# A change to a kernel

A Trainium2 kernel in raw Bass. Each change is traced through the code before it is run; then its result is given, and at the end why.

## The inputs

From the reference program:

~~~python
kernel_name = 'mk_gnn_ffn_d1_gnn_r16_0338d9'
~~~

The reference program's inputs, by name, type and shape:

~~~text
x: float32 [625, 768]
src: int32 [20000]
dst: int32 [20000]
L0_gnn_W1: float32 [768, 1024]
L0_gnn_a_src1: float32 [4, 256]
L0_gnn_a_dst1: float32 [4, 256]
L0_gnn_b1: float32 [1024]
L0_gnn_g1: float32 [1024]
L0_gnn_be1: float32 [1024]
L0_gnn_Wr1: float32 [768, 1024]
L0_gnn_br1: float32 [1024]
L0_gnn_W2: float32 [1024, 768]
L0_gnn_a_src2: float32 [1, 768]
L0_gnn_a_dst2: float32 [1, 768]
L0_gnn_b2: float32 [768]
L0_gnn_g2: float32 [768]
L0_gnn_be2: float32 [768]
L0_gnn_Wr2: float32 [1024, 768]
L0_gnn_br2: float32 [768]
L0_ffn_ln1_g: float32 [768]
L0_ffn_ln1_b: float32 [768]
L0_ffn_ln2_g: float32 [768]
L0_ffn_ln2_b: float32 [768]
L0_ffn_Wq: float32 [12, 768, 64]
L0_ffn_Wk: float32 [12, 768, 64]
L0_ffn_Wv: float32 [12, 768, 64]
L0_ffn_Wp: float32 [768, 768]
L0_ffn_bp: float32 [768]
L0_ffn_Wg: float32 [768, 8]
L0_ffn_W1: float32 [8, 768, 3072]
L0_ffn_b1: float32 [8, 3072]
L0_ffn_W2: float32 [8, 3072, 768]
L0_ffn_b2: float32 [8, 768]
~~~

## The kernel

This version passes the check below. Parts that the changes do not touch are left out, as marked.

~~~python
from contextlib import ExitStack
import concourse.bass as bass
from concourse import mybir
F32, F16, I32, U32 = mybir.dt.float32, mybir.dt.float16, mybir.dt.int32, mybir.dt.uint32
ACT = mybir.ActivationFunctionType
ALU = mybir.AluOpType
AX_X = mybir.AxisListType.X
BIG = 1e30
BANK = 512
SLOT = 2 * BANK
SLOTS = 4
EARLY_RES2 = 2
# ... lines 13 to 16 left out
def item_plan(T, HEADS, FH, FC):
# ... lines 18 to 53 left out
    plan += [(("OT", t), "D") for t in range(T)]
    for t in range(T + 3):
        if t < T:
            plan.append((("proj", t), "D"))
        if 2 <= t < T + 2:
            plan.append((("h2T", t - 2), "A"))
        if t >= 3:
            plan.append((("gate", t - 3), "A"))
    plan += [(("rank",), "D"), (("ids0",), "D"), (("ids",), "D")]
    return plan
def gnn_moe_kernel(nc, x, src, dst, g_W1, g_as1, g_ad1, g_b1, g_g1, g_be1, g_Wr1, g_br1, g_W2, g_as2, g_ad2,
                   g_b2, g_g2, g_be2, g_Wr2, g_br2, ln1_g, ln1_b, ln2_g, ln2_b, Wq, Wk, Wv, Wp, bp, Wg,
                   W1, b1, W2, b2, out):
    N, D = x.shape
    NE = src.shape[0]
    P = 125
    T = N // P
    HEADS, HID = g_as1.shape
    HC = HEADS * HID
    FH, _, HS = Wq.shape
    E, _, DF = W1.shape
    KD, KH = D // 128, HC // 128
# ... lines 76 to 85 left out
    NB = T + E - 1
# ... lines 87 to 96 left out
    with ExitStack() as ctx:
        def sem(name):
            return ctx.enter_context(nc.semaphore(name))
# ... lines 100 to 103 left out
        psum = ctx.enter_context(nc.psum_tensor("psum", [128, SLOTS * SLOT], F32))
        def A(slot, at, n, parts=128):
            return area[0:parts, slot * SW + at:slot * SW + at + n]
        def v3(ap, a):
            return ap.rearrange("p (a b) -> p a b", a=a)
        T_ = low[:, 0:TW]
        X_ = low[0:P, TW:TW + XW]
# ... lines 111 to 113 left out
        h1T = [v3(T_[:, q * KH * (N + 1) // 2:(q + 1) * KH * (N + 1) // 2].bitcast(F16), KH) for q in range(2)]
        tok = v3(X_, T)
# ... lines 116 to 120 left out
        def parts(slot, n):
            return [A(slot, q * n // 2, n // 2).bitcast(F16) for q in range(2)]
# ... lines 123 to 127 left out
        oh_src = A(5, 0, AHEAD_G * J * NP // 2, P).bitcast(F16)
        oh_dst = A(5, AHEAD_G * J * NP // 2, AHEAD_G * J * 64, P).bitcast(F16)
        iota16 = A(2, 3556, 313, P).bitcast(F16)
        zero16 = A(2, 3869, BANK // 2).bitcast(F16)
# ... lines 132 to 139 left out
        distance = A(2, 4125, NP // 2, P).bitcast(F16)
# ... lines 141 to 149 left out
        wq_parts = [T_[:, q * KD * D // 2:(q + 1) * KD * D // 2].bitcast(F16) for q in range(2)]
# ... lines 151 to 153 left out
        OT = [v3(T_[:, q * KD * (N + 1) // 2:(q + 1) * KD * (N + 1) // 2].bitcast(F16), KD) for q in range(2)]
        hT = [v3(A(4, q * KD * (N + 1) // 2, KD * (N + 1) // 2).bitcast(F16), KD) for q in range(2)]
        assert KD * (N + 1) <= KD * D and T == 5
        QW, KW = T * 64, FC * NP // 2
# ... lines 158 to 160 left out
        QT = [[v3(q_places[2 * h + part].bitcast(F16), T) for part in range(2)] for h in range(FH)]
        KT = [v3(A(3, part * KW, KW).bitcast(F16), FC) for part in range(2)]
        Vt = [v3(A(2, part * T * D // 2, T * D // 2, P).bitcast(F16), T) for part in range(2)]
        O = v3(A(0, 0, T * D, P), T)
        causal = A(3, 2 * KW, N, P)
        bp_row = A(3, 2 * KW + N, D, P)
# ... lines 167 to 170 left out
        attT = [[v3(A(4, at + part * T * 64, T * 64, P).bitcast(F16), T) for part in range(2)]
                for at in (0, T * 128)]
        n2 = v3(A(5, 0, T * D, P), T)
        h2T = v3(A(4, 0, KD * N), KD)
        b2_rows = A(2, 4096, D, 64 + E)
        b1_rows = A(3, 2 * KW + N + D + P + QW + 1, CW, 112)
        assert 2 * KW + N + D + P + QW + 1 + CW <= SW and E * C == 48
        W1W, W2W = KD * CW // 2, CK * D // 2
        w1_s = [[v3(A(c, q * W1W, W1W).bitcast(F16), KD) for q in range(2)] for c in range(C)]
        w2_s = [[v3(A(c, 2 * W1W + q * W2W, W2W).bitcast(F16), CK) for q in range(2)] for c in range(C)]
# ... lines 181 to 191 left out
        ht = [v3(carve(D // 2).bitcast(F16), KD) for _ in range(2)]
        hid = [carve(CW) for _ in range(2)]
        hidT = [[v3(carve(CW // 2).bitcast(F16), CK) for _ in range(2)] for _ in range(2)]
# ... lines 195 to 225 left out
        wg_s = small(128, KD, E)
# ... lines 227 to 233 left out
        assert at3 + 45 <= SW
        at2 = [5120]
        def scratch(parts, *shape):
            n = shape[0] * (shape[1] if len(shape) == 2 else 1)
            v = A(2, at2[0], n, parts)
            at2[0] += n
            assert at2[0] <= SW
            return v3(v, shape[0]) if len(shape) == 2 else v
        lg, sel, cum = scratch(P, T, E), scratch(P, T, E), scratch(P, T + 1, E)
        tmx, pos_f = scratch(P, T), scratch(P, T)
        iota8, desc8, zero8, least8 = (scratch(P, E) for _ in range(4))
        nblk, nblk_sum, start, active, active_sum, order, base8, junk8 = (scratch(P, E) for _ in range(8))
# ... lines 246 to 252 stand in the diff
        here16 = v3(scratch(P, T * NB // 2).bitcast(F16), T)
        ids_f = scratch(128, NB)
        id16 = scratch(P, (T + 1) // 2).bitcast(F16)[:, 0:T]
        far, spot0 = scratch(P, T), scratch(P, T)
        row_hot, row_hot0 = (v3(A(2, q * T * 64, T * 64, P).bitcast(F16), T) for q in range(2))
        b2_parts = T_[0:112, 3760:3760 + D // 2].bitcast(F16)
        ids_all = T_[:, 3760 + D // 2:3760 + D // 2 + NB + 3].bitcast(U32)
        ids_now, ids_next, ids_first = (T_[:, 3760 + D // 2 + NB + k:3760 + D // 2 + NB + k + 1].bitcast(U32)
                                        for k in (3, 4, 5))
        assert KD * (N + 1) <= 3760 and 3760 + D // 2 + NB + 6 <= 4400
        b1_parts = T_[0:112, 4400:4400 + CW // 2].bitcast(F16)
        b1_pick = T_[0:112, 4400 + CW // 2:4400 + CW // 2 + E * C // 2].bitcast(F16)
# ... lines 265 to 271 left out
        made = sem("made")
# ... lines 273 to 291 left out
        g_high, g_low = sem("g_high"), sem("g_low")
        w_high, w_low = sem("w_high"), sem("w_low")
        h1_high, hT_high, hT_low, OT_high = sem("h1_high"), sem("hT_high"), sem("hT_low"), sem("OT_high")
        inverted = sem("inverted")
        sc_exp, part_high = sem("sc_exp"), sem("part_high")
        y1_ok, routed, n2_out, total_out = sem("y1_ok"), sem("routed"), sem("n2_out"), sem("total_out")
        raw_in = [sem(f"raw_in{q}") for q in range(RING)]
        high_ok, low_ok = sem("high_ok"), sem("low_ok")
        hthi_ok = sem("hthi_ok")
        turned_ok = sem("turned_ok")
        xt_in, xt_used, xtT, ht_ok = sem("xt_in"), sem("xt_used"), sem("xtT"), sem("ht_ok")
        hid_mm, hid_cp, hid_tr, hid_relu, hid_used = (sem(n) for n in ("hid_mm", "hid_cp", "hid_tr", "hid_relu", "hid_used"))
# ... lines 304 to 312 stand in the diff
        def free(pe, name):
            if item[name] >= SLOTS:
                who, n = emptied[item[name] - SLOTS]
                pe.wait_ge(act_emptied if who == "A" else dve_emptied, n)
        def done(eng, name):
            eng.wait_ge(made, item[name] + 1)
        def was_emptied(eng, name):
            who, n = emptied[item[name]]
            eng.wait_ge(act_emptied if who == "A" else dve_emptied, n)
        def tview(name, k, n, parts=128):
            return v3(place(name, k * 128, parts), k)[:, :, 0:n]
        def bcast(row, parts):
# ... lines 325 to 343 left out
        def expert_blocks(eng, convert, converted, first_tokens, block_steps, block_end):
# ... lines 345 to 349 left out
            with eng.Fori(0, blocks) as b:
                e = eng.value_load(tab[0:1, 0, bass.ds(b, 1)], min_val=0, max_val=E - 1)
                a = eng.value_load(tab[0:1, 1, bass.ds(b, 1)], min_val=0, max_val=E - 1)
# ... lines 353 to 372 left out
        def _(sp):
            sp.dma_start(edge_i[:, 0, :], src.rearrange("(g n) -> g n", g=G)).then_inc(edges_in, 16)
            sp.dma_start(edge_i[:, 1, :], dst.rearrange("(g n) -> g n", g=G)).then_inc(edges_in, 16)
            for t in range(T):
                for r0, r1 in ((0, 112), (112, P)):
                    sp.dma_start(tok[r0:r1, t, :], x[t * P + r0:t * P + r1, :]).then_inc(x_in[t], 16)
# ... lines 379 to 387 left out
            sp.dma_start(wg_s[:, :, :], Wg.rearrange("(k p) e -> p k e", p=128)).then_inc(small_in, 16)
# ... lines 389 to 416 left out
            sp.dma_start(bp_row, bcast(bp, P)).then_inc(late_in, 16)
            for p0 in (0, 64):
                sp.dma_start(b2_rows[p0:p0 + E, :], b2).then_inc(late_in, 16)
            for p0, chunks in ((0, C), (E * C, 2), (64, C)):
                for c in range(chunks):
                    sp.dma_start(b1_rows[p0 + c * E:p0 + (c + 1) * E, :], b1[:, c * CW:(c + 1) * CW]).then_inc(late_in, 16)
# ... lines 423 to 446 left out
            sp.wait_ge(routed, 1)
            blocks = sp.value_load(nblocks[0:1, 0:1], min_val=1, max_val=NB)
            with sp.Fori(0, blocks) as b:
                e = sp.value_load(tab[0:1, 0, bass.ds(b + 1, 1)], min_val=0, max_val=E - 1)
                a = sp.value_load(tab[0:1, 1, bass.ds(b + 1, 1)], min_val=0, max_val=E - 1)
# ... lines 452 to 460 left out
        def _(pool):
            n = [0]
            def link(ins):
                n[0] += 1
                ins.then_inc(pstep, 1)
                pool.wait_ge(pstep, n[0])
# ... lines 467 to 482 left out
            def inverse_root(t0, t1):
                norms[0] += 1
                pool.wait_ge(var_ok, norms[0])
                link(pool.tensor_scalar(rstd[:, t0:t1], mv[:, t0:t1, 1], EPS, None, ALU.add))
# ... lines 487 to 503 left out
            link(pool.tensor_tensor(row2["be2"], row2["be2"], row2["br2"], ALU.add))
            def inverse_root_twice(t):
# ... lines 506 to 508 left out
                link(pool.tensor_scalar(once, var, EPS, None, ALU.add))
# ... lines 510 to 512 left out
                link(pool.tensor_scalar(square, square, EPS, None, ALU.add))
                link(pool.tensor_tensor(square, square, half[:, t:t + 1], ALU.pow))
                pool.tensor_tensor(twice, once, square, ALU.mult).then_inc(rstd_ok, 1)
            def shift_x(t):
                pool.wait_ge(x2_in[t], 32)
                pool.tensor_tensor(total[:, t, :], total[:, t, :], row2["be2"], ALU.add).then_inc(epi_b, 1)
# ... lines 519 to 528 left out
                inverse_root_twice(t)
            pool.wait_ge(w_low, 2)
            link(pool.memset(A(5, 0, 19 * QW), 0.0))
            link(pool.memset(A(4, KD * D, 4 * QW), 0.0))
            pool.memset(q_places[-1], 0.0).then_inc(zeroed, 1)
            pool.wait_ge(w_low, 3)
            link(pool.memset(causal, 0.0))
            link(pool.affine_select(out=causal[:, N - P:N], in_=causal[:, N - P:N], compare_op=ALU.is_ge, fill=-BIG,
                                    base=0, pattern=[[-1, P]], channel_multiplier=1))
            pool.wait_ge(hT_low, T)
            link(pool.memset(ones16, 1.0))
            link(pool.memset(before, 1.0))
# ... lines 541 to 546 stand in the diff
            link(pool.iota(token_id, pattern=[[P, T]], base=-NOWHERE, channel_multiplier=1,
                           allow_small_or_imprecise_dtypes=True))
            link(pool.tensor_copy(id16, token_id))
            link(pool.iota(first_rows, pattern=[[BR, NB + 1]], base=0, channel_multiplier=0,
                           allow_small_or_imprecise_dtypes=True))
            link(pool.iota(iota128, pattern=[[1, 128]], base=0, channel_multiplier=0,
                           allow_small_or_imprecise_dtypes=True))
            link(pool.iota(block_no, pattern=[[1, NB]], base=0, channel_multiplier=0, allow_small_or_imprecise_dtypes=True))
            link(pool.iota(iota8, pattern=[[1, E]], base=0, channel_multiplier=0, allow_small_or_imprecise_dtypes=True))
            pool.iota(desc8, pattern=[[-1, E]], base=E, channel_multiplier=0,
                      allow_small_or_imprecise_dtypes=True).then_inc(consts, 1)
            done(pool, ("KT", FC - 1))
# ... lines 559 to 571 left out
            def fetch_tokens(column, copies):
                pool.tensor_copy(ids_next, column).then_inc(ids_copied, 1)
                pool.wait_ge(ids_copied, copies)
                pool.sem_inc(go, 1)
                pool.indirect_dma_start(xt, None, n2_dram, bass.IndirectOffsetOnAxis(ap=ids_next, axis=0),
                                        bounds_check=N - 1, oob_is_err=False).then_inc(xt_in, 16)
            def fetch_rest(column, copies):
                pool.tensor_copy(ids_now, column).then_inc(ids_copied, 1)
                pool.wait_ge(ids_copied, copies)
                pool.sem_inc(go, 1)
                pool.indirect_dma_start(y_o, None, total_dram, bass.IndirectOffsetOnAxis(ap=ids_now, axis=0),
                                        bounds_check=N - 1, oob_is_err=False).then_inc(rest_in, 16)
            def send_rows():
# ... lines 585 to 591 stand in the diff
            pool.wait_ge(routed, 1)
            blocks = pool.value_load(nblocks[0:1, 0:1], min_val=1, max_val=NB)
            pool.wait_ge(total_out, ROWS_OUT)
            pool.wait_ge(ht_ok, 1)
            fetch_tokens(ids_all[:, 2:3], 1)
            with pool.Fori(0, blocks) as b:
                pool.wait_ge(y_cp, b + 1)
                pool.sem_inc(go, 1)
                send_rows()
                pool.wait_ge(y_out, b * 16 + 16)
                pool.sem_inc(go, 1)
                fetch_rest(ids_all[:, bass.ds(b + 1, 1)], b * 2 + 2)
                pool.wait_ge(ht_ok, b + 2)
                pool.sem_inc(go, 1)
# ... lines 606 to 608 left out
            pool.sem_inc(go, 1)
            send_rows()
            pool.wait_ge(y_out, blocks * 16 + 16)
            pool.sem_inc(go, 1)
            pool.wait_ge(xt_in, blocks * 16 + 32)
            pool.sem_inc(go, 1)
        @block.scalar
        def _(act):
# ... lines 617 to 631 left out
            for d in range(T):
# ... lines 633 to 636 left out
                act.sem_inc(distance_ok[d], 1)
                act.sem_inc(src_act_ready[d], 1)
                with act.Fori(0, groups) as i:
# ... lines 640 to 643 left out
                    act.sem_inc(act_turn, 1)
# ... lines 645 to 647 left out
                copy(("xl1", d), xl1[:, d, :], place(("xl1", d), HC, P))
# ... lines 649 to 656 left out
            def xl2_copy(t):
                done(act, ("xl2", t))
                emptied_by(("xl2", t), act.activation(xl2[:, t, :], place(("xl2", t), D, P), ACT.Copy, scale=1.0 / SCALE_UP))
# ... lines 660 to 665 left out
            for layer, heads in ((1, HEADS), (2, 1)):
# ... lines 667 to 678 left out
                for i in range(n + 2):
# ... lines 680 to 684 left out
                    def source_row(h):
                        copy(("src_row", layer, h), src_row[h % 2], place(("src_row", layer, h), N, P))
                    if i < n:
# ... lines 688 to 690 left out
                        if t == 0:
                            was_emptied(act, ("src_row", layer, h))
# ... lines 693 to 701 left out
                    if layer == 1 and i == 2:
                        copy(("res1", 0), res1_early[0], place(("res1", 0), HC, P))
# ... lines 704 to 706 left out
                    if layer == 1 and i - 2 in RES1_HALVES:
                        t, q = RES1_HALVES[i - 2]
                        copy(("res1", t, q), res1_early[t][:, q * BANK:(q + 1) * BANK], place(("res1", t, q), BANK, P))
                    if layer == 2 and i == 2:
                        for t in range(EARLY_RES2):
                            done(act, ("res2", t))
                            emptied_by(("res2", t), act.activation(res2_early[t], place(("res2", t), D, P), ACT.Copy,
# ... lines 714 to 718 left out
            def V_high(t):
                done(act, ("V", t))
                act.activation(Vt[0][:, t, :], place(("V", t), D, P), ACT.Copy, scale=1.0 / SCALE_UP).then_inc(part_high, 1)
            act.wait_ge(small_in, 80)
            def hT_high_part(t):
# ... lines 724 to 731 left out
                was_emptied(act, ("hT", t))
# ... lines 733 to 742 left out
            for c in range(FC):
# ... lines 744 to 746 left out
                for q, rows in enumerate(HALVES):
                    ins = act.activation(QT[2 * c + q][0][rows, :, 0:P], v3(place(("QT", c), N), T)[rows], ACT.Copy,
                                         scale=1.0 / SCALE_UP)
                ins.then_inc(part_high, 1)
            for c in range(FC):
                done(act, ("KT", c))
                act.activation(KT[0][:, c, 0:N], place(("KT", c), N), ACT.Copy, scale=1.0 / SCALE_UP).then_inc(part_high, 1)
            n = T * FH
            act.wait_ge(zeroed, 2)
            for i in range(n + 3):
# ... lines 757 to 763 left out
                if i < n:
                    was_emptied(act, ("score", i))
                    if i >= 4:
                        was_emptied(act, ("pv", i - 4))
# ... lines 768 to 771 left out
            for t in range(T):
                done(act, ("OT", t))
                act.activation(OT[0][:, :, t * P:(t + 1) * P], tview(("OT", t), KD, P), ACT.Copy).then_inc(OT_high, 1)
            act.wait_ge(late_in, LATE)
            act.activation(b1_parts, b1_rows, ACT.Copy).then_inc(b1_high, 1)
            act.wait_ge(zeroed, 3)
            for p0 in (0, 64):
                ins = act.activation(b2_parts[p0:p0 + E], b2_rows[p0:p0 + E], ACT.Copy)
            ins.then_inc(b2_high, 1)
            def early_high(u):
                act.wait_ge(raw_in[u], 16)
                act.activation(unit_parts(u)[0], raw_view(u), ACT.Copy).then_inc(high_ok, 1)
            for u in (0, 1):
                early_high(u)
            for t in range(T):
                done(act, ("h2T", t))
# ... lines 788 to 793 stand in the diff
            copy(("gate", T - 1), lg[:, T - 1, :], place(("gate", T - 1), E, P))
# ... lines 795 to 804 stand in the diff
            act.sem_inc(hid_cp, 2)
            def high_part(a, b, u):
                w, c, q = UNITS[u]
                if c == C - 1:
                    act.wait_ge(n2_out, ROWS_OUT)
                if c == 2:
                    was_emptied(act, ("ids",))
                act.wait_ge(raw_in[u % RING], a * (U // RING * 16) + (u // RING + 1) * 16)
                act.wait_ge(hid_mm if w == 1 else hid_used, b * C + (c + 1))
                act.activation(unit_parts(u)[0], raw_view(u), ACT.Copy).then_inc(high_ok, 1)
            def tokens_high(b):
                act.wait_ge(turned_ok, b + 1)
# ... lines 817 to 836 left out
        def _(dve):
            n = [0]
            def link(ins):
                n[0] += 1
                ins.then_inc(step, 1)
                dve.wait_ge(step, n[0])
# ... lines 843 to 872 left out
            link(dve.tensor_scalar(mm_s[:, 1:2], mm_s[:, 1:2], float(-P), None, ALU.add))
# ... lines 874 to 877 left out
            dve.sem_inc(bounds_v, 1)
            done(dve, ("edges",))
            dve.tensor_reduce(vm, place(("edges",))[0:2 * T, BANK:BANK + G], AX_X, ALU.max).then_inc(bounds_v, 1)
            emptied_by(("edges",), dve.tensor_copy(
                eT[:, :, :, 0:G], place(("edges",), 2 * J * G, P).rearrange("p (a j g) -> p a j g", a=2, j=J)))
            done(dve, ("bounds",))
            emptied_by(("bounds",), dve.tensor_copy(rr, place(("bounds",), 2 * T, 1)))
            was_emptied(dve, ("bounds",))
            rv = rr.rearrange("p (d a) -> p a d", a=2)
            link(dve.tensor_scalar(rv[:, 1, :], rv[:, 1, :], -1.0, float(G), ALU.mult, ALU.add))
# ... lines 888 to 895 left out
            for t in range(T + 1):
                if t < T:
                    dve.wait_ge(x_in[t], 32)
                    moments(tok, D, t, t + 1)
                if t >= 1:
                    dve.wait_ge(rstd_ok, t)
                    normal(tok[:, t - 1, :], tok[:, t - 1, :], t - 1).then_inc(ln_done["x0"], 1)
# ... lines 903 to 905 left out
            def attention_values(layer, t, heads, width, xl, rows):
                was_emptied(dve, (f"xl{layer}", t))
                for h in range(heads):
                    for q, (row, a, sign) in enumerate(zip(rows, (a_src, a_dst), (1.0, -1.0))):
                        junk = TW + (2 * h + q) * width
                        ins = dve.tensor_tensor_reduce(low[0:P, junk:junk + width], xl[:, t, h * width:(h + 1) * width],
                                                       row[:, h * width:(h + 1) * width], sign, 0.0, ALU.mult,
                                                       ALU.add, a[:, t, h:h + 1])
                link(ins)
            for d in range(T):
# ... lines 916 to 919 left out
                with dve.Fori(0, groups) as i:
                    dve.wait_ge(oh_used[d], i + 1)
                    dve.sem_inc(dve_turn, 1)
                    dve.tensor_tensor(v3(oh_dst[:, bass.ds(i % AHEAD_G * (J * 128), J * 128)], J)[:, :, 0:P], columns,
                                      eT[:, 1, :, bass.ds(lo + i, 1)].broadcast_to([P, J, P]), ALU.is_equal)
                    for j in range(J - 1):
                        ins = dve.tensor_scalar(oh_src[:, bass.ds(i % AHEAD_G * (J * NP) + j * NP, N)], iota16[:, 0:N],
                                                eT[:, 0, j, bass.ds(lo + i, 1)], None, ALU.is_equal)
# ... lines 928 to 932 left out
                emptied_by(("count", d), dve.tensor_copy(counts[:, d, :], place(("count", d), N, P)))
                was_emptied(dve, ("count", d))
                diag = counts[:, d, P * d:P * d + P]
                dve.tensor_tensor(diag, diag, ident[0:P, 0:P], ALU.add).then_inc(counted, 1)
# ... lines 937 to 952 left out
            def graph_attention(layer, heads, width, agg, bias_row, behind=None):
                n_, before_ = heads * T, 0 if layer == 1 else HEADS * T
                source_diagonals(layer, 0)
                for i in range(n_ + 3):
                    g = before_ + i
                    if i < n_:
# ... lines 959 to 963 left out
                        dve.tensor_tensor_reduce(z, z, absent[:, i % T, :], 1.0, 3e38, ALU.add, ALU.min,
# ... lines 965 to 967 left out
                    if 1 <= i <= n_:
                        dve.wait_ge(exp_ok, g)
                        q = slice((g - 1) % 4, (g - 1) % 4 + 1)
                        dve.tensor_scalar(rsum[:, q], rsum[:, q], 1e-16, None, ALU.add).then_inc(sum_ok, 1)
# ... lines 972 to 980 left out
                    if i >= 3:
# ... lines 982 to 985 left out
                        emptied_by(("agg", layer, i - 3), dve.scalar_tensor_tensor(
                            out=agg[:, t, h * width:(h + 1) * width], in0=place(("agg", layer, i - 3), width, P),
                            scalar=rinv[:, q], in1=bias_row[:, h * width:(h + 1) * width], op0=ALU.mult, op1=ALU.add))
                        if behind and h == heads - 1:
                            behind(t)
                was_emptied(dve, ("agg", layer, n_ - 1))
            dve.wait_ge(rows1_in, 64)
            rows_normed = norms[0]
            def shifted1(t):
                dve.wait_ge(rstd_ok, rows_normed + t + 1)
                return dve.scalar_tensor_tensor(out=agg1[:, t, :], in0=agg1[:, t, :], scalar=rstd[:, t:t + 1],
                                                in1=row1["be1"], op0=ALU.mult, op1=ALU.add)
            def behind1(t):
                was_emptied(dve, ("agg", 1, (HEADS - 1) * T + t))
# ... lines 1000 to 1007 left out
            def residual_row(t):
                if t < 3:
                    was_emptied(dve, ("res1", t, 1) if t else ("res1", 0))
                    link(dve.tensor_tensor(res1[:, t, :], res1_early[t], row1["br1"], ALU.add))
                else:
                    done(dve, ("res1", t))
                    emptied_by(("res1", t), dve.tensor_tensor(res1[:, t, :], place(("res1", t), HC, P), row1["br1"], ALU.add))
                    was_emptied(dve, ("res1", t))
            def join_residual(t):
                dve.wait_ge(epi_b, t + 1)
                dve.scalar_tensor_tensor(out=res1[:, t, :], in0=agg1[:, t, :], scalar=0.0, in1=res1[:, t, :],
                                         op0=ALU.max, op1=ALU.add).then_inc(epi_c, 1)
# ... lines 1020 to 1044 left out
            def residual_sum(t):
                dve.wait_ge(epi_b, T + t + 1)
                if t < EARLY_RES2:
                    was_emptied(dve, ("res2", t))
                    link(dve.tensor_tensor(total[:, t, :], res2_early[t], total[:, t, :], ALU.add))
                else:
                    done(dve, ("res2", t))
                    emptied_by(("res2", t), dve.scalar_tensor_tensor(
                        out=total[:, t, :], in0=place(("res2", t), D, P), scalar=1.0 / SCALE_UP, in1=total[:, t, :],
                        op0=ALU.mult, op1=ALU.add))
                    was_emptied(dve, ("res2", t))
                dve.wait_ge(epi_a, T + t + 1)
                dve.wait_ge(rstd_ok, first_norm + t + 1 + (t == T - 1))
                link(dve.scalar_tensor_tensor(out=total[:, t, :], in0=agg2[:, t, :], scalar=rstd[:, t:t + 1],
                                              in1=total[:, t, :], op0=ALU.mult, op1=ALU.add))
                moments(total, D, t, t + 1)
                roots[t] = norms[0]
            def first_norm_twice(t):
# ... lines 1063 to 1067 left out
                normal(tok[:, t, :], total[:, t, :], t)
# ... lines 1069 to 1071 left out
            def behind2(t):
                was_emptied(dve, ("agg", 2, t))
# ... lines 1074 to 1086 left out
            def V_low(t):
                dve.wait_ge(part_high, t + 1)
                emptied_by(("V", t), dve.scalar_tensor_tensor(
                    out=Vt[1][:, t, :], in0=place(("V", t), D, P), scalar=1.0 / SCALE_UP, in1=Vt[0][:, t, :],
# ... lines 1091 to 1106 left out
            for c in range(FC):
# ... lines 1108 to 1110 left out
                for q, rows in enumerate(HALVES):
                    hi_, lo_ = QT[2 * c + q]
                    ins = dve.scalar_tensor_tensor(
                        out=lo_[rows, :, 0:P], in0=v3(place(("QT", c), N), T)[rows], scalar=1.0 / SCALE_UP,
                        in1=hi_[rows, :, 0:P], op0=ALU.mult, op1=ALU.subtract)
                emptied_by(("QT", c), ins)
            for c in range(FC):
                dve.wait_ge(part_high, T + FC + c + 1)
                emptied_by(("KT", c), dve.scalar_tensor_tensor(
                    out=KT[1][:, c, 0:N], in0=place(("KT", c), N), scalar=1.0 / SCALE_UP, in1=KT[0][:, c, 0:N],
# ... lines 1121 to 1124 left out
            for i in range(n_ + 3):
                if i < n_:
# ... lines 1127 to 1130 left out
                    emptied_by(("score", i), dve.tensor_tensor_reduce(
                        abuf[i % ROWS][:, 0:w], place(("score", i), w, P), causal[:, N - w:N], -SCALE, 3e38,
                        ALU.add, ALU.min, negm[:, i % 4:i % 4 + 1]))
# ... lines 1134 to 1145 left out
                if i >= 3:
# ... lines 1147 to 1150 left out
                    emptied_by(("pv", i - 3), dve.tensor_scalar(O[:, t, h * HS:(h + 1) * HS],
                                                                place(("pv", i - 3), HS, P), rinv[:, q], None, ALU.mult))
            for t in range(T):
                columns = slice(t * P, (t + 1) * P)
                dve.wait_ge(OT_high, t + 1)
                emptied_by(("OT", t), dve.tensor_tensor(OT[1][:, :, columns], tview(("OT", t), KD, P),
                                                        OT[0][:, :, columns], ALU.subtract))
            dve.wait_ge(b2_high, 1)
            dve.tensor_tensor(b2_parts[64:64 + E], b2_rows[64:64 + E], b2_parts[64:64 + E], ALU.subtract).then_inc(b1_ok, 1)
            dve.wait_ge(b1_high, 1)
            dve.tensor_tensor(b1_parts[64:112], b1_rows[64:112], b1_parts[64:112], ALU.subtract).then_inc(b1_ok, 1)
            dve.tensor_tensor(b1_pick, ident[0:112, 0:E * C], ident[0:112, 64:112], ALU.add).then_inc(b1_ok, 1)
            dve.sem_inc(low_ok, U)
            def low_part(a, b, u):
                high_, low_ = unit_parts(u)
                dve.wait_ge(high_ok, a * U + (u + 1))
                dve.tensor_tensor(low_, raw_view(u), high_, ALU.subtract).then_inc(low_ok, 1)
# ... lines 1168 to 1180 stand in the diff
            was_emptied(dve, ("gate", T - 1))
            def tokens_low(b):
                dve.wait_ge(hthi_ok, b + 1)
                dve.tensor_tensor(ht[1], turned, ht[0], ALU.subtract).then_inc(ht_ok, 1)
            def by_token(ap, n=E):
                return bass.AP(tensor=ap.tensor, offset=ap.offset, ap=[ap.ap[0], [1, T], [0, n]])
            link(dve.tensor_reduce(tmx, lg, AX_X, ALU.max))
# ... lines 1188 to 1194 stand in the diff
            done(dve, ("rank",))
            emptied_by(("rank",), dve.tensor_copy(cum, v3(place(("rank",), (T + 1) * E, P), T + 1)))
            was_emptied(dve, ("rank",))
            link(dve.tensor_tensor(spot0, cum[:, 0:T, 0], far, ALU.add))
            for t in range(T):
                ins = dve.tensor_scalar(row_hot0[:, t, :], iota128, spot0[:, t:t + 1], None, ALU.is_equal)
            ins.then_inc(spots0_ok, 1)
            number = cum[:, T, :]
            link(dve.tensor_tensor(nblk, number, least8, ALU.is_gt))
            for q in range(1, T):
                link(dve.scalar_tensor_tensor(out=nblk, in0=number, scalar=float(q * BR), in1=nblk,
# ... lines 1206 to 1213 stand in the diff
            link(dve.tensor_tensor(start, nblk_sum, nblk, ALU.subtract))
            link(dve.tensor_tensor(order, active_sum, active, ALU.subtract))
            def over(ap, keep):
                return spread(ap, (1, NB, E), keep)
            link(dve.tensor_tensor(match, over(block_no, 1), over(start, 2), ALU.is_ge))
            link(dve.tensor_tensor(prod, over(block_no, 1), over(nblk_sum, 2), ALU.is_lt))
            link(dve.tensor_tensor(match, match, prod, ALU.mult))
            for q, what in enumerate((iota8, order)):
                link(dve.tensor_tensor(prod, match, over(what, 2), ALU.mult))
                link(dve.tensor_reduce(tab_f[:, q, :], prod, AX_X, ALU.add))
            link(dve.tensor_tensor(prod, over(block_no, 1), over(start, 2), ALU.is_equal))
            link(dve.tensor_tensor(prod, prod, match, ALU.mult))
            link(dve.tensor_reduce(tab_f[:, 2, :], prod, AX_X, ALU.add))
# ... lines 1227 to 1229 left out
            dve.tensor_copy(nblocks, nblk_sum[0:1, E - 1:E]).then_inc(routed, 1)
            dve.sem_inc(hid_relu, 2)
            link(dve.tensor_scalar(base8, start, float(BR), None, ALU.mult))
            link(dve.tensor_tensor(cum[:, 0:T, :], cum[:, 0:T, :], spread(base8, (P, T, E), 2), ALU.add))
            link(dve.tensor_tensor(sel, sel, cum[:, 0:T, :], ALU.mult))
            link(dve.tensor_reduce(pos_f, sel, AX_X, ALU.add))
            link(dve.tensor_tensor(reached, by_token(pos_f, NB + 1), spread(first_rows, (P, T, NB + 1), 2), ALU.is_ge))
            link(dve.tensor_reduce(block_of, reached[:, :, 1:NB + 1], AX_X, ALU.add))
            link(dve.scalar_tensor_tensor(out=row_in, in0=block_of, scalar=float(-BR), in1=pos_f, op0=ALU.mult, op1=ALU.add))
            for t in range(T):
                dve.tensor_scalar(row_hot[:, t, :], iota128, row_in[:, t:t + 1], None, ALU.is_equal)
            link(dve.tensor_tensor(here, reached[:, :, 0:NB], reached[:, :, 1:NB + 1], ALU.subtract))
            dve.tensor_tensor(here16, here, by_token(token_id, NB), ALU.mult).then_inc(spots_ok, 1)
            done(dve, ("ids",))
# ... lines 1244 to 1257 stand in the diff
                if 1 <= s_ <= C:
                    c = s_ - 1
                    dve.wait_ge(hidhi_ok, b * C + (c + 1))
                    dve.tensor_tensor(hidT[c % 2][1], v3(psum[:, (2 + c % 2) * BANK:(3 + c % 2) * BANK], CK),
                                      hidT[c % 2][0], ALU.subtract).then_inc(hid_relu, 1)
                    if c == C - 1:
                        tokens_low(b + 1)
            def block_end(b):
                dve.wait_ge(hid_used, b * C + 2 * C)
                dve.wait_ge(rest_in, b * 16 + 16)
                dve.tensor_tensor(v3(y_o, 2), v3(psum[:, 4 * BANK:6 * BANK], 2)[:, :, 0:D // 2], v3(y_o, 2),
                                  ALU.add).then_inc(y_cp, 1)
            dve.sem_inc(y_cp, 1)
            expert_blocks(dve, low_part, 2, None, block_steps, block_end)
        @block.tensor
        def _(pe):
            def turn(name, k, tile):
                free(pe, name)
                w = tile.shape[-1] // k
                parts = tile.shape[0]
                for q in range(k):
                    ins = pe.transpose(place(name)[0:w, q * 128:q * 128 + parts], tile[:, q * w:(q + 1) * w],
                                       ident[0:parts, 0:parts])
                ins.then_inc(made, 1)
            def product(name, k, left, right, width, parts, first=0, whole=True):
                if first == 0:
                    free(pe, name)
                at = first
                while at < width:
                    w = min(BANK, width - at)
                    for q in range(k):
                        ins = pe.matmul(place(name)[0:parts, at:at + w], left(q), right(q)[:, at:at + w],
                                        start=(q == 0), stop=(q == k - 1))
                    at += w
                if whole:
                    ins.then_inc(made, 1)
            pe.wait_ge(bounds_v, 1)
            out_e = place(("edges",))
# ... lines 1296 to 1299 left out
            pe.transpose(out_e[0:2 * T, BANK:BANK + G], v_b, ident[0:G, 0:G]).then_inc(made, 1)
            pe.wait_ge(bounds_v, 2)
            pe.transpose(place(("bounds",))[0:1, 0:2 * T], vm, ident[0:2 * T, 0:2 * T]).then_inc(made, 1)
            for t in range(T):
                pe.wait_ge(ln_done["x0"], t + 1)
                turn(("x0T", t), KD, tok[:, t, :])
            pe.wait_ge(w1g_in, 16)
            pe.wait_ge(bounds_r, 1)
            for d in range(T):
                pe.sem_inc(oh_used[d], AHEAD_G)
                was_emptied(pe, ("x0T", d))
                product(("xl1", d), KD, lambda k: aT6[:, k, d * P:(d + 1) * P], lambda k: w1_g[:, k, :], HC, P)
                groups = pe.value_load(ri[0:1, 2 * d:2 * d + 1], min_val=1, max_val=G)
                free(pe, ("count", d))
                low_, high = place(("count", d))[0:P, 0:BANK], place(("count", d))[0:P, BANK:N]
# ... lines 1315 to 1326 left out
                pe.matmul(high, zero16[:, 0:P], zero16[:, 0:N - BANK], start=False, stop=True).then_inc(made, 1)
            def by_x0_half(t, q):
                product(("res1", t, q), KD, lambda k: aT6[:, k, t * P:(t + 1) * P],
                        lambda k: wr1_g[:, k, q * BANK:(q + 1) * BANK], BANK, P)
            def graph_attention(layer, heads, width, xl, behind=None):
                n_, before_ = heads * T, 0 if layer == 1 else HEADS * T
                for i in range(n_ + 2):
                    if i == 0 or (i % T == T - 2 and i // T + 1 < heads):
                        name = ("src_row", layer, (i + 2) // T)
                        free(pe, name)
                        pe.wait_ge(row_ok, (i + 2) // T + 1 + (HEADS if layer == 2 else 0))
                        for c0, c1 in [(t * P, (t + 1) * P) for t in range(T - 1)] + [(N - P, BANK), (BANK, N)]:
                            ins = pe.matmul(place(name)[0:P, c0:c1], ones[0:P, 0:P],
                                            low[0:P, TW + XW + CWD + c0:TW + XW + CWD + c1], start=True, stop=True)
                        ins.then_inc(made, 1)
# ... lines 1342 to 1346 left out
                    if i >= 2:
                        h = (i - 2) // T
                        was_emptied(pe, ("probT", layer, i - 2))
                        product(("agg", layer, i - 2), T, lambda k: probT[i % 2][:, k, :],
# ... lines 1351 to 1353 left out
            def by_x0(t, first=0, width=HC, whole=True):
                product(("res1", t), KD, lambda k: aT6[:, k, t * P:(t + 1) * P], lambda k: wr1_g[:, k, :], width, P,
# ... lines 1356 to 1362 left out
            def by_h1(name, t, high_low, first=0, width=D, whole=True):
                product((name, t), 3 * KH, lambda k: h1T[PARTS[k % 3][0]][:, k // 3, t * P:(t + 1) * P],
                        lambda k: v3(high_low[PARTS[k % 3][1]], KH)[:, k // 3, :], width, P, first, whole)
            for t in range(T + 1):
# ... lines 1367 to 1369 left out
                if t >= 1:
                    was_emptied(pe, ("h1T", t - 1))
# ... lines 1372 to 1379 left out
            for name, t in NORM_ORDER:
# ... lines 1381 to 1385 left out
                if name == "V":
                    pe.wait_ge(w_low, 1)
                    pe.wait_ge(hT_low, t + 1)
                    product(("V", t), 3 * KD, lambda k: hT[PARTS[k % 3][0]][:, k // 3, t * P:(t + 1) * P],
                            lambda k: v3(wv_parts[PARTS[k % 3][1]], KD)[:, k // 3, :], D, P)
            def turned_product(name, c, high_low):
                product((name, c), 3 * KD,
# ... lines 1393 to 1400 left out
            was_emptied(pe, ("QT", FC - 1))
            was_emptied(pe, ("KT", FC - 1))
            n_ = T * FH
            def turn_scores(name, k, tile):
                free(pe, name)
                for q in range(k):
                    w = 128 if q < k - 1 else P
                    ins = pe.transpose(place(name)[0:w, q * 128:q * 128 + P], tile[:, q * P:q * P + w], ident[0:P, 0:P])
                ins.then_inc(made, 1)
            for i in range(n_ + 3):
                if i < n_:
                    t, h = divmod(i, FH)
                    product(("score", i), 3, lambda k: QT[h][PARTS[k][0]][:, t, :],
                            lambda k: KT[PARTS[k][1]][:, h // 2, :], (t + 1) * P, 128)
                if 2 <= i < n_ + 2:
                    t = (i - 2) // FH
                    pe.wait_ge(sc_exp, i - 1)
                    turn_scores(("attT", i - 2), t + 1, abuf[(i - 2) % ROWS])
                if i >= 3:
                    t, h = divmod(i - 3, FH)
                    if i == 3:
                        was_emptied(pe, ("V", T - 1))
                    was_emptied(pe, ("attT", i - 3))
                    product(("pv", i - 3), 3 * (t + 1), lambda k: attT[(i - 3) % 2][PARTS[k % 3][0]][:, k // 3, :],
                            lambda k: Vt[PARTS[k % 3][1]][:, k // 3, h * HS:(h + 1) * HS], HS, 128)
            was_emptied(pe, ("pv", n_ - 1))
# ... lines 1427 to 1451 stand in the diff
            for t in range(T):
                ins = pe.matmul(place(("ids0",), 1), row_hot0[:, t, :], id16[:, t:t + 1], start=(t == 0), stop=(t == T - 1))
            ins.then_inc(made, 1)
            def turn_tokens(b):
                pe.wait_ge(xt_in, b * 16 + 16)
                for k in range(KD):
                    ins = pe.transpose(psum[:, 6 * BANK + k * BR:6 * BANK + (k + 1) * BR],
                                       xt[:, k * 128:(k + 1) * 128], ident)
                ins.then_inc(xt_used, 1)
            turn_tokens(0)
            free(pe, ("ids",))
            pe.wait_ge(spots_ok, 1)
            for t in range(T):
                ins = pe.matmul(place(("ids",), NB), row_hot[:, t, :], here16[:, t, :], start=(t == 0), stop=(t == T - 1))
            ins.then_inc(made, 1)
            pe.wait_ge(routed, 1)
            blocks = pe.value_load(nblocks[0:1, 0:1], min_val=1, max_val=NB)
            pe.sem_inc(hid_tr, 2)
            pe.sem_inc(hid_mm, C)
            pe.sem_inc(hid_used, C)
            pe.wait_ge(b1_ok, 3)
            with pe.Fori(0, blocks) as b:
                e = pe.value_load(tab[0:1, 0, bass.ds(b, 1)], min_val=0, max_val=E - 1)
                a = pe.value_load(tab[0:1, 1, bass.ds(b, 1)], min_val=0, max_val=E - 1)
                def first_product(c):
# ... lines 1477 to 1480 left out
                    pe.matmul(psum[:, (c % 2) * BANK:(c % 2 + 1) * BANK],
                              b1_pick[:, bass.ds(e + c * E, 1)].broadcast_to([112, BR]), b1_parts, start=True, stop=False)
# ... lines 1483 to 1546 left out
~~~

## The check

Each version is built for the chip and then run in the instruction-level simulator with its race detector on. The run must end, and the outputs must be finite and agree with the reference within bounds. A version can fail by a data race, a semaphore race, a deadlock, NaN or inf, wrong values, a read of memory that it has not written, or a refusal by the build. The simulator fills memory that was never written with NaN and refuses most reads of bytes that still belong to an earlier tile.

## Change 1, to the kernel above

~~~diff
--- before.py
+++ after.py
@@ -246,7 +246,7 @@
         block_no, match, prod, tab_f = scratch(1, NB), scratch(1, NB, E), scratch(1, NB, E), scratch(1, 4, NB)
         before = A(3, 2 * KW + N + D, PP // 2, P).bitcast(F16)[:, 0:P]
         ones16 = scratch(P, PP // 2).bitcast(F16)[:, 0:P]
-        sel16 = v3(scratch(P, T * E // 2).bitcast(F16), T)
+        sel16 = v3(scratch(P, (T + 1) * E // 2).bitcast(F16), T + 1)
         reached, here = scratch(P, T, NB + 1), scratch(P, T, NB)
         first_rows, row_in, block_of = scratch(P, NB + 1), scratch(P, T), scratch(P, T)
         iota128 = scratch(P, 64).bitcast(F16)
@@ -304,9 +304,9 @@
         hidhi_ok = sem("hidhi_ok")
         y_cp, y_out, rest_in = sem("y_cp"), sem("y_out"), sem("rest_in")
         go = sem("go")
-        spots0_ok, ids0_ok = sem("spots0_ok"), sem("ids0_ok")
+        spots0_ok, turned_half = sem("spots0_ok"), sem("turned_half")
         spots_ok, ids_ok, ids_copied = sem("spots_ok"), sem("ids_ok"), sem("ids_copied")
-        sel_ok = sem("sel_ok")
+        sel_ok, h2T_part = sem("sel_ok"), sem("h2T_part")
         def place(name, n=SLOT, parts=128):
             s = item[name] % SLOTS
             return psum[0:parts, s * SLOT:s * SLOT + n]
@@ -541,6 +541,7 @@
             link(pool.affine_select(out=before, in_=before, compare_op=ALU.is_gt, fill=0.0,
                                     base=0, pattern=[[1, P]], channel_multiplier=-1))
             link(pool.memset(zero8, 0.0))
+            link(pool.memset(sel16[:, T, :], 0.0))
             link(pool.memset(least8, 0.0))
             link(pool.memset(least8[:, 0:1], -1.0))
             link(pool.memset(tab, 0))
@@ -585,7 +586,7 @@
                 pool.indirect_dma_start(out, bass.IndirectOffsetOnAxis(ap=ids_now, axis=0), y_o, None,
                                         bounds_check=N - 1, oob_is_err=False).then_inc(y_out, 16)
             pool.wait_ge(n2_out, ROWS_OUT)
-            pool.wait_ge(ids0_ok, 1)
+            was_emptied(pool, ("ids0",))
             pool.indirect_dma_start(xt, None, n2_dram, bass.IndirectOffsetOnAxis(ap=ids_first, axis=0),
                                     bounds_check=N - 1, oob_is_err=False).then_inc(xt_in, 16)
             pool.wait_ge(ids_ok, 1)
@@ -788,6 +789,8 @@
                 for k in range(KD):
                     ins = act.activation(h2T[:, k, t * P:(t + 1) * P], tview(("h2T", t), KD, P)[:, k, :],
                                          ACT.Identity, scale=cols[:, 2, k:k + 1], bias=cols[:, 3, k:k + 1])
+                    if k < KD - 1:
+                        ins.then_inc(h2T_part, 1)
                 emptied_by(("h2T", t), ins)
                 if t >= 1:
                     copy(("gate", t - 1), lg[:, t - 1, :], place(("gate", t - 1), E, P))
@@ -795,10 +798,11 @@
             for u in range(2, EARLY):
                 early_high(u)
             act.wait_ge(xt_used, 1)
-            for k in range(KD):
+            for k in range(KD // 2):
                 ins = act.activation(turned[:, k, :], psum[:, 6 * BANK + k * BR:6 * BANK + (k + 1) * BR],
                                      ACT.Identity, scale=cols[:, 2, k:k + 1], bias=cols[:, 3, k:k + 1])
-            ins.then_inc(turned_ok, 1)
+            ins.then_inc(turned_half, 1)
+            act.wait_ge(turned_half, 1)
             act.wait_ge(turned_ok, 1)
             act.activation(ht[0], turned, ACT.Copy).then_inc(hthi_ok, 1)
             act.wait_ge(routed, 1)
@@ -1168,13 +1172,16 @@
             for u in (0, 1):
                 low_part(0, 0, u)
             dve.wait_ge(late_in, LATE)
+            for t in range(T - 2, T):
+                link(dve.tensor_tensor(tok[:, t, :], tok[:, t, :], bp_row, ALU.add))
             for t in range(T):
                 done(dve, ("proj", t))
                 emptied_by(("proj", t), dve.scalar_tensor_tensor(
                     out=tok[:, t, :], in0=place(("proj", t), D, P), scalar=1.0 / SCALE_UP, in1=tok[:, t, :],
                     op0=ALU.mult, op1=ALU.add))
                 was_emptied(dve, ("proj", t))
-                link(dve.tensor_tensor(tok[:, t, :], tok[:, t, :], bp_row, ALU.add))
+                if t < T - 2:
+                    link(dve.tensor_tensor(tok[:, t, :], tok[:, t, :], bp_row, ALU.add))
                 variance(tok, D, t, t + 1)
                 normal(n2[:, t, :], tok[:, t, :], t).then_inc(ln_done["n2"], 1)
                 dve.tensor_tensor(total[:, t, :], total[:, t, :], tok[:, t, :], ALU.add).then_inc(summed, 1)
@@ -1188,7 +1195,7 @@
             link(dve.tensor_tensor(sel, lg, by_token(tmx), ALU.is_equal))
             link(dve.tensor_tensor(sel, sel, spread(desc8, (P, T, E), 2), ALU.mult))
             link(dve.tensor_reduce(tmx, sel, AX_X, ALU.max))
-            dve.tensor_tensor(sel16, sel, by_token(tmx), ALU.is_equal).then_inc(sel_ok, 1)
+            dve.tensor_tensor(sel16[:, 0:T, :], sel, by_token(tmx), ALU.is_equal).then_inc(sel_ok, 1)
             dve.tensor_tensor(sel, sel, by_token(tmx), ALU.is_equal).then_inc(sel_ok, 1)
             dve.wait_ge(sel_ok, 2)
             link(dve.tensor_scalar(far, sel[:, :, 0], -2.0 * NOWHERE, 2.0 * NOWHERE, ALU.mult, ALU.add))
@@ -1206,8 +1213,6 @@
                                               op0=ALU.is_gt, op1=ALU.add))
             done(dve, ("ids0",))
             emptied_by(("ids0",), dve.tensor_scalar(ids_first, place(("ids0",), 1), float(NOWHERE), None, ALU.add))
-            was_emptied(dve, ("ids0",))
-            dve.sem_inc(ids0_ok, 1)
             link(dve.tensor_scalar(active, nblk, 0.0, None, ALU.is_gt))
             link(dve.tensor_tensor_scan(nblk_sum, nblk, zero8, 0.0, ALU.add, ALU.add))
             link(dve.tensor_tensor_scan(active_sum, active, zero8, 0.0, ALU.add, ALU.add))
@@ -1244,14 +1249,15 @@
             emptied_by(("ids",), dve.tensor_scalar(ids_f, place(("ids",), NB), float(NOWHERE), None, ALU.add))
             was_emptied(dve, ("ids",))
             dve.tensor_copy(ids_all[:, 1:NB + 1], ids_f).then_inc(ids_ok, 1)
-            tokens_low(0)
-            dve.wait_ge(routed, 1)
-            def turn_in(b):
+            def turn_in(b, k0=0):
                 dve.wait_ge(xt_used, b + 1)
-                for k in range(KD):
+                for k in range(k0, KD):
                     ins = dve.tensor_scalar(turned[:, k, :], psum[:, 6 * BANK + k * BR:6 * BANK + (k + 1) * BR],
                                             cols[:, 2, k:k + 1], cols[:, 3, k:k + 1], ALU.mult, ALU.add)
                 ins.then_inc(turned_ok, 1)
+            turn_in(0, KD // 2)
+            tokens_low(0)
+            dve.wait_ge(routed, 1)
             def block_steps(b, e, s_):
                 if s_ == 3:
                     turn_in(b + 1)
@@ -1427,25 +1433,32 @@
             for t in range(T):
                 turn(("OT", t), KD, O[:, t, :])
             pe.wait_ge(weights_split, 2)
-            was_emptied(pe, ("OT", T - 1))
             pe.wait_ge(small_in, 80)
             for t in range(T + 3):
                 if t < T:
+                    was_emptied(pe, ("OT", t))
                     product(("proj", t), 3 * KD, lambda k: OT[PARTS[k % 3][0]][:, k // 3, t * P:(t + 1) * P],
                             lambda k: v3(wp_parts[PARTS[k % 3][1]], KD)[:, k // 3, :], D, P)
                 if 2 <= t < T + 2:
                     pe.wait_ge(ln_done["n2"], t - 1)
                     turn(("h2T", t - 2), KD, n2[:, t - 2, :])
                 if t >= 3:
-                    was_emptied(pe, ("h2T", t - 3))
-                    product(("gate", t - 3), KD, lambda k: h2T[:, k, (t - 3) * P:(t - 2) * P], lambda k: wg_s[:, k, :], E, P)
+                    free(pe, ("gate", t - 3))
+                    for k in range(KD):
+                        if k < KD - 1:
+                            pe.wait_ge(h2T_part, (t - 3) * (KD - 1) + k + 1)
+                        else:
+                            was_emptied(pe, ("h2T", t - 3))
+                        ins = pe.matmul(place(("gate", t - 3), E, P), h2T[:, k, (t - 3) * P:(t - 2) * P], wg_s[:, k, :],
+                                        start=(k == 0), stop=(k == KD - 1))
+                    ins.then_inc(made, 1)
             pe.wait_ge(sel_ok, 1)
             free(pe, ("rank",))
-            for t in range(T + 1):
-                for q in range(min(t + 1, T)):
-                    ins = pe.matmul(place(("rank",))[0:P, t * E:(t + 1) * E],
-                                    before if q == t else ones16, sel16[:, q, :],
-                                    start=(q == 0), stop=(q == min(t, T - 1)))
+            rank_out, picks = place(("rank",), (T + 1) * E, P), sel16.rearrange("p t e -> p (t e)")
+            pe.matmul(rank_out, before, picks, start=True, stop=False)
+            for far_ in range(1, T + 1):
+                ins = pe.matmul(rank_out[:, far_ * E:(T + 1) * E], ones16, picks[:, 0:(T + 1 - far_) * E], start=False,
+                                stop=(far_ == T))
             ins.then_inc(made, 1)
             free(pe, ("ids0",))
             pe.wait_ge(spots0_ok, 1)
~~~

### Trace

1. The diff in order.
   - `sel16` grows from T to T+1 groups of E fp16 (slot 2 scratch).
   - Semaphore `ids0_ok` goes; `turned_half` and `h2T_part` come.
   - Pool: memset of `sel16[:, T, :]`.
   - Pool: the `ids0_ok` wait becomes `was_emptied(pool, ("ids0",))`.
   - ACT: the first KD-1 `h2T` activations increment `h2T_part`.
   - ACT: first-block `turned` covers only k < KD // 2, with `turned_half`.
   - DVE: `bp_row` is added to `tok` t = 3, 4 before the proj loop.
   - DVE: `sel16` write is sliced; the ids0 self-wait and `sem_inc` are removed.
   - DVE: `turn_in(b, k0=0)`, with `turn_in(0, KD // 2)` ahead of `tokens_low(0)`.
   - PE: OT wait per t; gate product opened up per k; rank product as 6 wide matmuls.

2. Sizes. N = 625 from P = 125 and T = 5. `E * C == 48` and the expert rows fit E = 8, C = 6. `KD * (N + 1) <= 3760` allows KD = 6, D = 768. `sel16` goes from 20 to 24 words per partition, 16 bytes more. The total cannot be held against its limit because SW is left out. `w2_s` already needs 6144 words when CW = 512, and the printed scratch pieces sum to roughly 850 words above 5120. No refusal is visible.

3. Who writes `sel16[:, T, :]` before PE reads it? The memset is linked in the Pool chain that ends in `.then_inc(consts, 1)`. DVE reads `desc8`, written at the end of that chain, before producing `sel_ok`. The consts wait itself is in left-out lines, but `before` and `ones16` come to PE by the same path. DVE writes `[:, 0:T, :]`, then increments `sel_ok`, and PE waits for 1. All 48 columns are written by then.

4. Rank arithmetic. `rank_out` is [125, 48] and `picks` is [125, 48]. The first matmul, `start=True`, gives each column group t the value before·sel_t, and 0 for group 5. far_ = 1 adds ones·sel_(t-1) to groups 1 to 5; far_ = 3 adds sel_0..sel_2 to groups 3 to 5; far_ = 5 adds sel_0 to group 5. Group 2 thus has before·sel_2 + ones·(sel_1 + sel_0), and group 5 the full count. That matches the old loops. Does the narrow `stop` matter? The Trainium skill's PSUM page says `last_mm` behaves as flag 0, and the first matmul set the bits of all 48 columns, so later ones add. Values are right.

5. Pool now waits for `dve_emptied` at ids0's count. `emptied_by(("ids0",), ...)` is attached to the instruction that writes `ids_first`, so the wait covers the data. The later `ids` increment comes from the same in-order engine and cannot precede it. DVE's next op on `nblk` does not touch `ids_first`. The removed self-wait protected nothing else printed.

6. `h2T_part`: 5 increments per t. PE waits (t-3)*5 + k + 1: 1..5 for tile 0, 11..15 for tile 2, 21..25 for tile 4; k = 5 uses `was_emptied(("h2T", t - 3))`, whose increment is on the last activation. The counts agree.

7. Does PE now write a gate bank that ACT is still reading? Numbering from proj0 = 0: h2T0..4 are 3, 5, 8, 10, 12 and gate0..4 are 6, 9, 11, 13, 14. Slots mod 4 (up to a common shift): gate/h2T are 2/3, 1/1, 3/0, 1/2, 2/0. The one shared pair is gate1 with h2T1, and `free(pe, ("gate", 1))` waits for item 5, which is h2T1 itself, fully emptied. Closed. gate3 (13) waits for gate1, which ACT copies right after h2T2; no cycle.

8. OT waits. proj(t) reads columns t*P..(t+1)*P of both OT parts. DVE's subtract for t follows `dve.wait_ge(OT_high, t + 1)`, so OT(t) emptied covers ACT's part too. Slots: proj0 frees OT1, proj1 frees OT2, proj2 frees OT3, h2T0 frees OT4. No PSUM overwrite. DVE and ACT both finish all OT tiles before their next stage in program order.

9. Early `bp_row` add. It follows `dve.wait_ge(late_in, LATE)`, and each is linked. PE's reads of `tok` for x0T precede the OT transposes, whose `made` count DVE has already waited for. For t = 3, 4 the sum is tok + bp_row + proj/SCALE_UP, the same within rounding, and `was_emptied(dve, ("proj", t))` orders the write before `variance`. Closed.

10. `turned`, values and counts. ACT writes k = 0, 1, 2, waits for its own `turned_half` 1, then `turned_ok` 1 from DVE's k = 3, 4, 5, then writes `ht[0]` and increments `hthi_ok`. DVE waits for `hthi_ok` 1 in `tokens_low(0)`, which carries both halves. `turned_ok` is 1 after block 0 and b + 2 after `turn_in(b + 1)`, as before. PE raises `xt_used` before making `ids`, so no deadlock arises. SBUF is ordered.

11. `turned`, PSUM side. Are the two engines in separate banks? PE's transposes write `psum[:, 6 * BANK + k * BR ...]` with the full `ident`, and the one-hot rows compare against 128 values, so BR = 128. ACT reads columns 0..383 past 6*BANK: bank 6. DVE reads k = 3 at 384..511, still bank 6, then k = 4 and 5 at 512..767 in bank 7. Splitting at KD // 2 = 3 cuts inside a bank of four chunks, so ACT's three reads and DVE's first read share bank 6 on all partitions.

12. Does anything order those reads? Both sides wait for `xt_used` ≥ 1. Before `turn_in(0, 3)` DVE waits for `done(dve, ("ids",))` and its emptied count; PE's path to ids goes through `free(ids)` (gate3, an earlier ACT copy) and `spots_ok` (DVE). None depends on ACT's `turned` activations. `turned_half` is waited for only by ACT, and `hthi_ok` comes after DVE's read. So nothing orders them either way. Three activations with pointer scale and bias take about a microsecond, against five small matmuls and two short DVE ops after `xt_used`, and ACT may also arrive late from `early_high`. Overlap is open on ordinary timing.

13. Are two readers harmless? The Trainium skill's PSUM page says no: a ScalarE read with a VectorE read in one bank and quadrant raises `PSUM_COLLISION` even at disjoint columns, and the readers mostly get wrong data. Elsewhere in the printed code, where ACT and DVE read one PSUM tile, as in OT, V, KT and QT, the DVE read waits for ACT's; before the change, ACT alone read the first block's token banks.

14. Weighing. Rank, gate, OT, bias and ids0 edits close. The one fault is the unordered ACT and DVE reading of bank 6 in the first block's `turned`, a PSUM bank conflict. The remaining doubt is whether the detector counts two reads. The forecast is a race report there.

Verdict before the run: it fails with a data race (chance of passing: 35 in 100).

### Result

The version failed with a data race.

~~~text
PsumBankConflict: PSUM bank conflict (core 0): DVE READ(psum) and the earlier Activation READ(psum) both use PSUM bank 6, partitions 0-31, and nothing orders them: the earlier instruction is Activation instruction #436 and engine DVE is only synchronized with Activation instructions through #429.
Prior Instruction I-1903 : ACT Activation out=[dt.float32@low_set+256:[[15813, 128], [1, 128]]] in=[dt.float32@psum_set+3328:[[4096, 128], [1, 128]], dt.float32@smalls_set+409:[[528, 128], [1, 1]], dt.float32@smalls_set+403:[[528, 128], [1, 1]], 0] func=ActivationFunctionType.Identity  update:S[turned_half]++1
Current Instruction I-4296 : DVE TensorScalarPtr wait:S[xt_used]>=1 out=[dt.float32@low_set+384:[[15813, 128], [1, 128]]] in=[dt.float32@psum_set+3456:[[4096, 128], [1, 128]], dt.float32@smalls_set+404:[[528, 128], [1, 1]], dt.float32@smalls_set+410:[[528, 128], [1, 1]]] op0=AluOpType.mult reverse0=False op1=AluOpType.add reverse1=False apply_transpose=False is_tensor_scalar_addr=False is_scalar_tensor_tensor=False is_tensor_tensor_scan=False negate_second_output=False 
~~~

## Trying a fix

Steps 11 and 12 found this fault. Activation I-1903 reads psum_set+3328, chunk k = 2; DVE I-4296 reads psum_set+3456, chunk k = 3. Both lie in bank 6 (3072 to 3583), and DVE knows Activation only through #429, short of #436.

~~~diff
--- before.py
+++ after.py
@@ -799,5 +799,5 @@
                 early_high(u)
             act.wait_ge(xt_used, 1)
-            for k in range(KD // 2):
+            for k in range(BANK // BR):
                 ins = act.activation(turned[:, k, :], psum[:, 6 * BANK + k * BR:6 * BANK + (k + 1) * BR],
                                      ACT.Identity, scale=cols[:, 2, k:k + 1], bias=cols[:, 3, k:k + 1])
@@ -1256,5 +1256,5 @@
                                             cols[:, 2, k:k + 1], cols[:, 3, k:k + 1], ALU.mult, ALU.add)
                 ins.then_inc(turned_ok, 1)
-            turn_in(0, KD // 2)
+            turn_in(0, BANK // BR)
             tokens_low(0)
             dve.wait_ge(routed, 1)
~~~

With BR = 128 the split is at chunk 4, so Activation reads only bank 6 and DVE only bank 7. Together they still write all six chunks, and both semaphore counts stay at 1. PE's next transposes follow xt_in, whose fetch waits for ht_ok, after both reads. No scratch is added. The doubt is an ordering fault in left-out expert lines, or a value fault in rank or gate that the early stop hid; a pass is more likely. Chance of passing: 83 in 100.

The patched version passed the check.

The run confirms the cure under the check; the patched version was not run on a chip. ACT's four reads fill bank 6 and DVE's two lie in bank 7, so the shared bank is gone and no order is added. The halves become 4 and 2 chunks, and the overlap of the two engines stays. The later `turn_in(b + 1)` runs on DVE alone, and the printed code shows no second place to mend.

## Why change 1 failed

The deciding rule is in the Trainium skill's PSUM page: two engines on one bank and quadrant collide, reads included, even at disjoint columns. Before the change ACT alone read the first block's six chunks, so PE was the only other engine on those banks: `xt_used` orders its write before the reads, and `xt_in`, whose fetch follows `ht_ok`, orders its next write after them. When the reads overlap on a chip, `PSUM_COLLISION` is raised and the readers mostly get wrong data (not run).

The trace in hindsight. Steps 11 and 12 decided it: one placed k = 3 in bank 6, the other found no edge between the two engines. One clause is inexact: step 9 says that DVE has already waited for the `made` count of the OT transposes, but the printed DVE loop waits for `OT_high`, which ACT raises after its own `done(act, ("OT", t))`; the order holds through ACT. The result settles the doubt in step 14: the checker does count two reads. The patched version's pass accepts the rank, gate, OT, bias and `ids0` edits together under the check, as the trace had closed them; none was run alone. Step 3 rested on a left-out wait for `consts`, and step 13, for QT, on a DVE wait in left-out lines; step 2 could not hold the space total against its limit. Step 12's timing was an estimate that the verdict did not need.

To carry over. When a copy out of PSUM is split between ScalarE and VectorE, check that the split falls on a 512-word bank boundary, or that the two engines read different 32-partition quadrants, or that one engine's read waits for the other's; disjoint columns in one bank and quadrant are not enough, even when both engines only read.
